# A change to a kernel

A Trainium2 kernel in Tile. Each change is traced through the code before it is run; then its result is given, and at the end why.

## The inputs

The reference program's inputs, by name, type and shape:

~~~text
x: float32 [4, 512, 256]
ctx_1024: float32 [4, 1024, 256]
mask_1x1xSxS2_ik0: int32 [1, 1, 512, 1024]
L0_attn_w_qkv: float32 [256, 3072]
L0_attn_w_o: float32 [1024, 256]
L0_attn_log_p: float32 [16, 1, 1]
L0_attn_log_a: float32 [16, 1, 1]
L0_attn_w1: float32 [32, 32]
L0_attn_b1: float32 [32]
L0_attn_w2: float32 [32, 16]
L0_attn_b2: float32 [16]
L0_xattn_Wq: float32 [256, 256]
L0_xattn_Wk: float32 [256, 256]
L0_xattn_Wv: float32 [256, 256]
L0_xattn_Wo: float32 [256, 256]
L0_xattn_bo: float32 [256]
L0_ffn_Wq: float32 [256, 512]
L0_ffn_Wk: float32 [256, 512]
L0_ffn_Ws: float32 [256, 40]
L0_ffn_Wd: float32 [256, 40]
L0_ffn_Wv: float32 [5, 256, 64]
L0_ffn_Wo: float32 [5, 64, 256]
L1_attn_W_qkv: float32 [768, 256]
L1_attn_W_o: float32 [256, 256]
L1_xattn_w_q: float32 [256, 256]
L1_xattn_b_q: float32 [256]
L1_xattn_w_k: float32 [256, 256]
L1_xattn_b_k: float32 [256]
L1_xattn_w_v: float32 [256, 256]
L1_xattn_b_v: float32 [256]
L1_xattn_w_o: float32 [256, 256]
L1_xattn_b_o: float32 [256]
L1_ffn_gate_w: float32 [32, 256]
L1_ffn_gate_bias: float32 [32]
L1_ffn_w_gate: float32 [32, 128, 256]
L1_ffn_w_up: float32 [32, 128, 256]
L1_ffn_w_down: float32 [32, 256, 128]
L1_ffn_sh_gate: float32 [256, 256]
L1_ffn_sh_up: float32 [256, 256]
L1_ffn_sh_down: float32 [256, 256]
~~~

## The kernel

This version passes the check below. Parts that the changes do not touch are left out, as marked.

~~~python
from contextlib import ExitStack
import numpy as np
import concourse.bass as bass
import concourse.tile as tile
from concourse import mybir
from concourse.masks import make_identity
F32 = mybir.dt.float32
BF16 = mybir.dt.bfloat16
I32 = mybir.dt.int32
AF = mybir.ActivationFunctionType
ALU = mybir.AluOpType
AX = mybir.AxisListType
PSUM = bass.MemoryType.PSUM
P = 128
B, S, D = 4, 512, 256
NT = B * S // P
TB = S // P
SC = 1024
H = 16
FH, FE, FD = 8, 5, 64
E, NX = 32, 34
EPS = 1e-5
BIG = -float(2 ** 30)
NEG = -1e30
class Ctx:
    pass
def t_(pool, shape, dtype, tag, bufs=None):
    return pool.tile(list(shape), dtype, name=tag, tag=tag, bufs=bufs)
def moments(k, work, b):
    nc = k.nc
    mv = t_(work, [P, TB, 2], F32, "ln_mv", 2)
    rstd = t_(work, [P, TB], F32, "ln_rstd", 2)
    def tile_(i):
        st = t_(work, [P, 6], F32, "ln_st", 2)
        nc.vector.bn_stats(out=st, in_=k.x[:, b * TB + i, :])
        nc.vector.bn_aggr(out=mv[:, i, :], in_=st)
    def root():
        nc.vector.tensor_scalar(rstd, mv[:, :, 1], EPS, None, ALU.add)
        nc.gpsimd.tensor_tensor(rstd, rstd, k.mhalf[:, 0:TB], ALU.pow)
    return mv, rstd, [lambda i=i: tile_(i) for i in range(TB)] + [root]
def normed(k, work, b, mv, rstd):
    xn = t_(work, [P, TB, D], F32, "ln_xn", 1)
    for i in range(TB):
        k.nc.vector.tensor_scalar(
            xn[:, i], k.x[:, b * TB + i, :], mv[:, i, 0:1], rstd[:, i : i + 1],
            ALU.subtract, ALU.mult,
        )
    return xn
def transposed(k, xn, xnT, i):
    tp = k.ps()
    for c in range(2):
        k.nc.tensor.transpose(tp[:, c * P : (c + 1) * P], xn[:, i, c * P : (c + 1) * P], k.ident)
    k.nc.scalar.copy(
        xnT[:, :, i * P : (i + 1) * P], tp[:, 0:256].rearrange("p (c t) -> p c t", c=2)
    )
def layernorm_T(k, work, b, xnT):
    mv, rstd, units = moments(k, work, b)
    for u in units:
        u()
    xn = normed(k, work, b, mv, rstd)
    for i in range(TB):
        transposed(k, xn, xnT, i)
def proj(k, out, lhsT, rhs, start=True, stop=True):
    for c in range(2):
        k.nc.tensor.matmul(
            out, lhsT=lhsT(c), rhs=rhs(c), start=start and c == 0, stop=stop and c == 1
        )
def add_to_x(k, tok, y):
    k.nc.vector.tensor_tensor(k.x[:, tok, :], k.x[:, tok, :], y, ALU.add)
def l0_attn(k, a):
    nc = k.nc
    with ExitStack() as ctx:
        wp = ctx.enter_context(k.tc.tile_pool(name="a0_w", bufs=1))
        work = ctx.enter_context(k.tc.tile_pool(name="a0_work", bufs=1))
        dp = ctx.enter_context(k.tc.tile_pool(name="a0_dram", bufs=1, space=bass.MemoryType.DRAM))
        hpp = ctx.enter_context(k.tc.tile_pool(name="a0_hp", bufs=1, space=PSUM))
        ring = ctx.enter_context(k.tc.tile_pool(name="a0_ring", bufs=6, space=PSUM))
# ... lines 78 to 107 left out
        xnTs, scr, sts, shifts, hds = {}, {}, {}, {}, {}
        def norm(b):
            xnTs[b] = t_(work, [P, 2, S], F32, "xnT", 1)
            layernorm_T(k, work, b, xnTs[b])
        def turned(b, side, g):
            w = t_(work, [P, 2, 2, P], F32, "wqk", 3)
            nc.sync.dma_start(out=w, in_=a["l0a_wqk"][:, side, g])
            xnT = xnTs[b]
            tc_ = t_(work, [P, 2, S], F32, "rope_c", 1)
            ts_ = t_(work, [P, 2, S], F32, "rope_s", 1)
            for half in range(2):
                ps = k.ps()
                proj(k, ps, lambda c: w[:, half, c, :], lambda c: xnT[:, c, :])
                nc.vector.tensor_tensor(tc_[:, half], ps, cs[:, 0, :], ALU.mult)
                nc.vector.tensor_tensor(ts_[:, half], ps, cs[:, 1, :], ALU.mult)
            nc.gpsimd.tensor_tensor(qk[:, side, 0, g, :], tc_[:, 0], ts_[:, 1], ALU.subtract)
            nc.gpsimd.tensor_tensor(qk[:, side, 1, g, :], tc_[:, 1], ts_[:, 0], ALU.add)
        def values(b, i, n):
            ps = k.ps()
            proj(
                k, ps, lambda c: xnTs[b][:, c, i * P : (i + 1) * P],
                lambda c: wv[:, c, n * 512 : (n + 1) * 512],
            )
            nc.scalar.copy(v[:, i, n * 512 : (n + 1) * 512], ps)
# ... lines 132 to 157 left out
        def fetch(b, ib):
            n = (ib + 1) * P
            of = scr.pop((b, ib)).rearrange("(q g i) h j -> q (i h) g j", q=4, g=4)
            sts[b, ib] = []
            for q in range(4):
                st = t_(work, [P, 4, S - P + P * (ib % 2)], F32, f"st{ib % 2}", 4)
                nc.sync.dma_start(out=st[:, :, :n], in_=of[q])
                sts[b, ib].append(st)
        def hidden(b, ib, g):
            n = ib * P + 8 * g + 8
            s = sts[b, ib][g // 4][:, g % 4, :]
            hp = t_(hpp, [P, 2, 512], F32, "hp")
            for half in range(2):
                rows = slice(half * 64, half * 64 + 64)
                nc.tensor.matmul(hp[:, half, :n], lhsT=w1s[rows], rhs=s[rows, :n], start=True, stop=True)
            hd = hds[b, ib, g] = t_(work, [P, 2, S], F32, "hd", 2)
            nc.vector.tensor_tensor(hd[:, :, :n], hp[:, :, :n], hk[:, :, S - n :], ALU.add)
            nc.scalar.activation(hd[:, :, :n], hd[:, :, :n], AF.Gelu)
            nc.gpsimd.tensor_tensor(s[:, :n], s[:, :n], kerm[:, S - n :], ALU.add)
# ... lines 177 to 192 left out
        def softmax(b, ib, half):
            shift = shifts.pop((b, ib, half))
            den = t_(work, [P, 8], F32, "den", 2)
            for j in range(8):
                g = half * 8 + j
                n = ib * P + 8 * g + 8
                s = sts[b, ib][g // 4][:, g % 4, :]
                nc.scalar.activation(
                    s[:, :n], s[:, :n], AF.Exp, bias=shift[:, j : j + 1], accum_out=den[:, j : j + 1]
                )
                if g < 15:
                    nc.gpsimd.memset(s[:, n : (ib + 1) * P], 0.0)
            nc.vector.reciprocal(den, den)
            for j in range(8):
                g = half * 8 + j
                n = ib * P + 8 * g + 8
                s = sts[b, ib][g // 4][:, g % 4, :]
                nc.gpsimd.tensor_scalar(s[:, :n], s[:, :n], den[:, j : j + 1], None, ALU.mult)
# ... lines 211 to 236 left out
                        lhsT=v[:, jb, h * 64 : h * 64 + 64], rhs=pj[:, h, :], start=True, stop=True,
                    )
            if jb == 0:
                nc.scalar.copy(oT, op)
            else:
                nc.vector.tensor_tensor(oT, op, oT, ALU.add)
        def rows(b, ib):
            oT = oTs.pop((b, ib))
            sts.pop((b, ib))
            y = k.ps()
            for c in range(8):
                nc.tensor.matmul(
                    y[:, :D], lhsT=oT[:, c, :], rhs=wo[:, c, :], start=c == 0, stop=c == 7
                )
            add_to_x(k, b * TB + ib, y[:, :D])
        def begin_list(b):
            out = [(1.5, lambda: norm(b))]
            return out + [(3.6, lambda s=s, g=g: turned(b, s, g)) for g in range(4) for s in range(2)]
        def value_list(b):
            return [(1.8, lambda i=i, n=n: values(b, i, n)) for i in range(TB) for n in range(2)]
        def score_list(b, ib):
            ng = (4, 2, 1, 1)[ib]
            return [
                (0.45 * (ib + 1) * ng, lambda g=g: scores(b, ib, g, ng)) for g in range(0, 4, ng)
            ]
        def output_list(b, ib, hf):
            out = []
            for jb in range(ib + 1):
                out += [(1.5, lambda jb=jb: turn(b, ib, hf, jb)), (1.5, lambda jb=jb: output(b, ib, hf, jb))]
            for i in range(1, len(out) - 1, 2):
                out[i], out[i + 1] = out[i + 1], out[i]
            if hf:
                out.append((3.5, lambda: rows(b, ib)))
            return out
        with k.tc.manual_schedule(
            engines={mybir.EngineType.PE, mybir.EngineType.Activation}
        ):
            for _, f in begin_list(0) + score_list(0, 0) + score_list(0, 1) + value_list(0):
                f()
            fetch(0, 0)
            first, free, last = [], [], None
            for t, (b, ib) in enumerate(blocks):
                if t + 2 < len(blocks):
                    nb, ni = blocks[t + 2]
                    if ni == 0:
                        free += begin_list(nb)
                    free += score_list(nb, ni)
                fetched = t + 1 == len(blocks)
                gap = 2.6 + 8 * (0.35 + 0.13 * (ib + 1))
                before, due = None, 0.0
                for g in range(16):
                    hidden(b, ib, g)
                    if g == 1 and last:
                        softmax(*last, 1)
                    if g == 9:
                        softmax(b, ib, 0)
                    if g == 4 and last:
                        first += output_list(*last, 1)
                        if ib == 0:
                            first += value_list(b)
                    if g == 5:
                        before = len(first)
                    if g == 13:
                        first += output_list(b, ib, 0)
                    rest = sum(x for x, _ in first + free)
                    if g < 4 and last:
                        rest += 3.0 * blocks[t - 1][1] + 6.5 + 14.0 * (ib == 0)
                    if g < 13:
                        rest += 3.0 * (ib + 1)
                    share = max(1.0, (rest - 14.0 - (0, 2, 1)[(g < 4) + (g < 12)] * 7.0) / (16 - g))
                    due = min(due, 0.0) + (share + 6.0 if g in (3, 11) else share)
                    while due > 0.0 and (free or first):
                        x, f = first.pop(0) if first else free.pop(0)
                        if before:
                            before -= 1
                        f()
                        due -= x
                    if g == 12:
                        while before:
                            first.pop(0)[1]()
                            before -= 1
                    if before == 0 and not fetched:
                        fetch(*blocks[t + 1])
                        fetched = True
                    if g:
                        refined(b, ib, g - 1)
                refined(b, ib, 15)
                last = (b, ib)
            softmax(*last, 1)
            for _, f in first + free + output_list(*last, 1):
                f()
NORM = 2 * TB + 2
class Part:
    def __init__(self, prep, nk, y_rows, causal=False, masked=None):
        self.prep, self.nk, self.y_rows, self.causal, self.masked = prep, nk, y_rows, causal, masked
def heads16(k, work, parts, first, more=()):
    nc = k.nc
    ng = 4 * len(parts)
    part = lambda g: parts[min(g, ng - 1) // 4]
    size = lambda g: part(g).nk // P
    plain = not any(p.causal or p.masked for p in parts)
    late = 1 if plain else 2
    start = [0]
    for g in range(ng):
        start.append(start[-1] + size(g))
    seq = [(g, s) for g in range(ng) for s in range(size(g))]
    total = len(seq)
    slots, pos, ptr = [], {}, 0
    for t in range(total):
        lead = size(seq[min(t + 3, total - 1)][0]) + 2
        while ptr < min(t + lead, total):
            slots.append((None, ptr))
            ptr += 1
        pos[t] = len(slots)
        slots.append((t, ptr if ptr < total else None))
        ptr += ptr < total
    at_first = {u: i for i, (_, u) in enumerate(slots) if u is not None}
    def slot(t):
        return pos[0] + t if t < 0 else pos[t] if t < total else pos[total - 1] + t - total + 1
    batch, mx, q2s, pts, avs, uns, ons, oTs = {}, {}, {}, {}, {}, {}, {}, {}
    def on_pe(g, h):
        return part(g).masked is not None and h >= 2
    def step(t, u, heads):
        pa, pb = {}, {}
        if t:
            g, kb = t
            this = part(g)
            kT, c = batch[g // 4][1], g % 4
            q0 = kb * P if this.causal else 0
            w = S - q0
            if t not in pts:
                pts[t] = t_(work, [P, 4, 512], F32, "pT", 3)
            pT = pts[t]
        if u:
            ug, s = u
            other = part(ug)
            nh = other.nk // 512
            uqT, ukT = batch[ug // 4][:2]
            uc = ug % 4
            qb, kh = ((1, 0, 3, 2)[s], 0) if other.causal else divmod(s, nh)
            uw = (qb + 1) * P if other.causal else 512
            if ug not in mx:
                mx[ug] = t_(work, [P, TB, nh, 4], F32, f"mx{nh}", 3)
        for h in heads:
            if t:
                pa[h] = k.ps()
            if u:
                pb[(h + 2) % 4] = k.ps()
        for h in heads:
            if t:
                rows = slice(h * 32, h * 32 + 32)
                nc.tensor.matmul(
                    pa[h][:, :w], lhsT=kT[rows, c, kb * P : (kb + 1) * P], rhs=q2s[g][rows, q0:],
                    start=True, stop=not on_pe(g, h), tile_position=(h * 32, 0),
                )
            if u:
                r = (h + 2) % 4
                rows = slice(r * 32, r * 32 + 32)
                nc.tensor.matmul(
                    pb[r][:, :uw], lhsT=uqT[rows, uc, qb * P : (qb + 1) * P],
                    rhs=ukT[rows, uc, kh * 512 : kh * 512 + uw],
                    start=True, stop=True, tile_position=(r * 32, 0),
                )
        for h in pa:
            if on_pe(g, h):
                nc.tensor.matmul(
                    pa[h], lhsT=k.identb, rhs=this.masked["mask_kT"][:, kb, :], start=False,
                    stop=True,
                )
        for h in pa:
            nc.scalar.activation(pT[:, h, :w], pa[h][:, :w], AF.Exp)
        if t and this.causal:
            block = pT[:, heads[0] : heads[-1] + 1, 0:P]
            nc.gpsimd.affine_select(
                out=block, in_=block, compare_op=ALU.is_ge, fill=0.0, base=0,
                pattern=[[0, len(heads)], [1, P]], channel_multiplier=-1,
            )
        if t and this.masked and heads[-1] == 3:
            nc.vector.tensor_tensor(
                pT[:, 0:2], pT[:, 0:2],
                this.masked["keep_kT"][:, kb, :].unsqueeze(1).to_broadcast([P, 2, 512]), ALU.min,
            )
        for r in pb:
# ... lines 420 to 428 left out
            nc.vector.tensor_tensor_reduce(
                out=junk[:, :uw], in0=pb[r][:, :uw], in1=mask,
                scale=1.0, scalar=-3.0e38, op0=ALU.add, op1=ALU.max, accum_out=to,
            )
    def lowest(g):
        m = mx.pop(g)
        if part(g).nk > 512:
            m2 = t_(work, [P, TB, 4], F32, "m2", 2)
            nc.vector.tensor_tensor(m2, m[:, :, 0, :], m[:, :, 1, :], ALU.max)
        else:
            m2 = m[:, :, 0, :]
        nc.vector.tensor_scalar(k.m4[g % 2][:, :, :, 16], m2, -1.0, None, ALU.mult)
    def fold(g):
        tp = k.ps()
        for qb in range(TB):
            nc.tensor.transpose(
                tp[:, qb * P : (qb + 1) * P], k.m4[g % 2][:, qb].rearrange("p h e -> p (h e)"),
                k.ident,
            )
        q2s[g] = t_(work, [P, S], F32, "q2", 2)
        nc.vector.tensor_tensor(q2s[g], tp, batch[g // 4][0][:, g % 4, :], ALU.add)
    def output(g, kb):
        v, c = batch[g // 4][2], g % 4
        nkb = size(g)
        q0 = kb * P if part(g).causal else 0
        pT = pts.pop((g, kb))
        if kb == 0:
            avs[g] = t_(k.avp, [P, 512], F32, "av")
        for h in range(4):
            nc.tensor.matmul(
                avs[g][h * 32 : h * 32 + 32, q0:],
                lhsT=v[:, kb, (c * 4 + h) * 32 : (c * 4 + h) * 32 + 32],
                rhs=pT[:, h, : S - q0], start=kb == 0, stop=kb == nkb - 1,
                tile_position=(0, h * 32),
            )
        if kb == nkb - 1:
            uns[g] = t_(work, [P, 512], F32, "un", 1)
            nc.scalar.copy(uns[g], avs.pop(g))
    def divide(g):
        un = uns.pop(g)
        tp = k.ps()
        for qb in range(TB):
            nc.tensor.transpose(tp[:, qb * P : (qb + 1) * P], un[:, qb * P : (qb + 1) * P], k.ident)
        tp = tp.rearrange("p (q h e) -> p q h e", q=TB, h=4)
        rec = t_(work, [P, TB, 4, 1], F32, "rec", 2)
        nc.vector.reciprocal(rec, tp[:, :, :, 16:17])
        if g % 2 == 0:
            ons[g // 2] = t_(work, [P, TB, 8, 16], F32, "on", 1)
        nc.vector.tensor_tensor(
            ons[g // 2][:, :, g % 2 * 4 : g % 2 * 4 + 4, :], tp[:, :, :, 0:16],
            rec.to_broadcast([P, TB, 4, 16]), ALU.mult,
        )
    def turn(g):
        b, c = g // 4, g % 4 // 2
        on = ons.pop(g // 2)
        tp = k.ps()
        for qb in range(TB):
            nc.tensor.transpose(
                tp[:, qb * P : (qb + 1) * P], on[:, qb].rearrange("p h e -> p (h e)"), k.ident
            )
        if c == 0:
            oTs[b] = t_(work, [P, 2, S], F32, "oT", 1)
        nc.scalar.copy(oTs[b][:, c, :], tp)
    def rows(j, i):
        parts[j].y_rows(i, oTs[j][:, :, i * P : (i + 1) * P])
    todo = {}
    def at(i, f, *x):
        todo.setdefault(i, []).append((f, x))
    def begin(j):
        qT, kT, v, units = parts[j].prep()
        batch[j] = qT, kT, v
        return units
    ET = mybir.EngineType
    with k.tc.manual_schedule(engines={ET.PE, ET.DVE, ET.Pool, ET.SP}):
        units = begin(0)
        for u in units[:first]:
            u()
        units = units[first:]
        for i, u in enumerate(units):
            at(i * (pos[0] - 2) // len(units), u)
        for g in range(ng):
            end = slot(start[g + 1] + late)
            at(slot(start[g] - 3), lowest, g)
            at(slot(start[g] - 2), fold, g)
            at(end, divide, g)
            if g % 2:
                at(end + 1, turn, g)
            if g % 4 == 3:
                for i in range(TB):
                    at(end + 2 + i // (1 if size(g) > 4 else 2), rows, g // 4, i)
        for j in range(1, len(parts)):
            i0 = at_first[start[4 * j - 4]] + 1
            i1 = slot(start[4 * j - 4]) + 1
            i2 = at_first[start[4 * j]] - (4 if parts[j].causal else 2)
            def divide_up(j=j, i0=i0, i1=i1, i2=i2):
                units = begin(j)
                for i, u in enumerate(units[:NORM]):
                    at(i0 + i * (i1 - i0) // NORM, u)
                for i, u in enumerate(units[NORM:]):
                    at(i1 + i * (i2 - i1) // (len(units) - NORM), u)
            at(i0 - 1, divide_up)
        for i, u in enumerate(more):
            at(pos[0] + 2 + i * (total - size(0)) // len(more), u)
        for i in range(len(slots) + late + 6):
            t, u = slots[i] if i < len(slots) else (None, None)
            this = seq[t] if t is not None else None
            ahead = seq[u] if u is not None else None
            both = this and ahead
            if this or ahead:
                step(this, ahead, (0, 1) if both else (0, 1, 2, 3))
            done = t - late if t is not None else i - len(slots) + total - late
            if (t is not None or i >= len(slots)) and 0 <= done < total:
                output(*seq[done])
            if both:
                step(this, ahead, (2, 3))
            for f, x in todo.pop(i, ()):
                f(*x)
def pools16(k, ctx, name):
    wp = ctx.enter_context(k.tc.tile_pool(name=name + "_w", bufs=1))
    work = ctx.enter_context(k.tc.tile_pool(name=name + "_work", bufs=1))
    ring = ctx.enter_context(k.tc.tile_pool(name=name + "_ring", bufs=7, space=PSUM))
    k.avp = ctx.enter_context(k.tc.tile_pool(name=name + "_av", bufs=1, space=PSUM))
    k.ps = lambda: t_(ring, [P, 512], F32, "ps")
    return wp, work
def padded(k, wp, nk, a):
    nc = k.nc
    k.m4, bufs = [], []
    for i in range(2):
        k.m4.append(t_(wp, [P, TB, 4, 32], F32, f"m4_{i}"))
        bufs.append((
            t_(wp, [P, 4, S], F32, f"qT{i}"), t_(wp, [P, 4, nk], F32, f"kT{i}"),
            t_(wp, [P, nk // P, 512], F32, f"v{i}"),
        ))
    def preset(i, lo=0, hi=nk):
        qT, kT, v = bufs[i]
        ve = v[:, lo // P : hi // P].rearrange("p b (h e) -> p (b h) e", e=32)
        if i == lo == 0:
            for m4 in k.m4:
                nc.gpsimd.memset(m4, 0.0)
        nc.gpsimd.memset(kT[:, :, lo:hi], 0.0)
        for h in range(4):
            r = h * 32 + 16
            nc.sync.dma_start(out=kT[r : r + 1, :, lo:hi], in_=a["ones"][:, :, lo:hi])
        if lo == 0:
            nc.gpsimd.memset(qT, 0.0)
        nc.gpsimd.memset(ve[:, :, 17:32], 0.0)
        nc.gpsimd.memset(ve[:, :, 16:17], 1.0)
    return bufs, preset
def spread(k, to, of, rows=((0, 0, 16),), eng=None):
    to = to.rearrange("p (c j) n -> p j c n", j=2)
    for h in range(8):
        for a, b, n in rows:
            r = h % 4 * 32 + a
            (eng or k.nc.sync).dma_start(
                out=to[r : r + n, h // 4], in_=of[h * 16 + b : h * 16 + b + n]
            )
def pools(k, ctx, name):
    wp = ctx.enter_context(k.tc.tile_pool(name=name + "_w", bufs=1))
    work = ctx.enter_context(k.tc.tile_pool(name=name + "_work", bufs=1))
    k.big = ctx.enter_context(k.tc.tile_pool(name=name + "_big", bufs=2, space=PSUM))
    k.small = ctx.enter_context(k.tc.tile_pool(name=name + "_small", bufs=2, space=PSUM))
    k.ps = lambda: t_(k.small, [P, 512], F32, "small")
    return wp, work
def load(k, wp, a, name, dtype=F32, eng=None, tag=None):
    w = t_(wp, a[name].shape, dtype, tag or name)
    (eng or k.nc.sync).dma_start(out=w, in_=a[name])
    return w
def l0_xattn(k, a):
    with ExitStack() as ctx:
        wp, work = pools16(k, ctx, "l0x")
        bufs, preset = padded(k, wp, SC, a)
        k.masked, more = masks(k, work, a)
        parts = cross(k, a, "l0x_", wp, work, bufs, preset)
        heads16(k, work, parts, 23, more=more)
def l1_heads(k, a):
    with ExitStack() as ctx:
        wp, work = pools16(k, ctx, "l1")
        bufs, preset = padded(k, wp, SC, a)
        parts = causal(k, a, wp, work, bufs, preset)
        parts += cross(k, a, "l1x_", wp, work, bufs, None, k.masked)
        heads16(k, work, parts, 19)
def cross(k, a, pre, wp, work, bufs, preset, masked=None):
    nc = k.nc
    if True:
        rest = {}
        def fetch(*names):
            for n in names:
                if n == "keep_kT":
                    of = t_(wp, [P, 2560], F32, "held").bitcast(BF16)[:, : SC // P * S]
                    rest[n] = of.rearrange("p (b q) -> p b q", b=SC // P)
                else:
                    rest[n] = t_(wp, masked[n].shape, masked[n].dtype, n)
                nc.sync.dma_start(out=rest[n], in_=masked[n])
        def later():
            for n in ("wk", "wq", "bqk", "wo", "bo", "wv") + ("bv",) * (masked is not None):
                rest[n] = load(k, wp, a, pre + n, tag="l1_wv" if masked and n == "wv" else None)
            if masked:
                fetch("scale", "mask_q")
            else:
                rest["scale"] = t_(wp, [P, S], F32, "scale")
                nc.gpsimd.memset(rest["scale"], 0.25)
        def bias():
            wo = rest["wo"]
            bvb = t_(work, [P, 2, P], F32, "un", 1)
            nc.vector.tensor_copy(bvb, rest["bv"].unsqueeze(2).to_broadcast([P, 2, P]))
            ps = k.ps()
            proj(k, ps[:, :D], lambda c: bvb[:, c, :], lambda c: wo[:, c, :])
            nc.vector.tensor_tensor(rest["bo"], ps[:, :D], rest["bo"], ALU.add)
        def prep(b):
            cT = t_(work, [P, 2, SC], F32, "cT", 1)
            nc.sync.dma_start(out=cT, in_=a["ctxT"][:, b])
            if b == 0:
                later()
            xnT = t_(work, [P, 2, S], F32, "xnT", 1)
            qT, kT, v = bufs[b % 2]
            xs = {}
            mv, rstd, stats = moments(k, work, b)
            def norm():
                if b == 0 and masked:
                    bias()
                xs[0] = normed(k, work, b, mv, rstd)
                xb = k.x[:, b * TB : (b + 1) * TB, :]
                nc.gpsimd.tensor_tensor(xb, xb, rest["bo"].unsqueeze(1).to_broadcast([P, TB, D]), ALU.add)
            def keys(c, n):
                if n == c == 0:
                    xs["k"] = t_(work, [P, 2, SC], F32, "stage", 1)
                cols = slice(n * 256, (n + 1) * 256)
                ps = k.ps()
                proj(
                    k, ps[:, :256], lambda i: rest["wk"][:, i, c * P : (c + 1) * P],
                    lambda i: cT[:, i, cols],
                )
                nc.scalar.activation(
                    xs["k"][:, c, cols], ps[:, :256], AF.Identity, bias=rest["bqk"][:, 2 + c : 3 + c]
                )
                if c and n == SC // 256 - 1:
                    spread(k, kT, xs["k"])
            def values(kb):
                ps = k.ps()
                proj(
                    k, ps[:, :D], lambda i: cT[:, i, kb * P : (kb + 1) * P], lambda i: rest["wv"][:, i, :]
                )
                nc.scalar.copy(
                    v[:, kb, :].rearrange("p (h e) -> p h e", e=32)[:, :, 0:16],
                    ps[:, :D].rearrange("p (h e) -> p h e", e=16),
                )
            def queries(c, n):
                if n == c == 0:
                    xs["q"] = t_(work, [P, 2, S], F32, "stage", 1)
                cols = slice(n * 256, (n + 1) * 256)
                ps = k.ps()
                proj(
                    k, ps[:, :256], lambda i: rest["wq"][:, i, c * P : (c + 1) * P],
                    lambda i: xnT[:, i, cols],
                )
                nc.vector.scalar_tensor_tensor(
                    xs["q"][:, c, cols], ps[:, :256], rest["bqk"][:, c : c + 1], rest["scale"][:, cols],
                    ALU.add, ALU.mult,
                )
                if c and n:
                    spread(k, qT, xs["q"])
                    if masked and b == 0:
                        fetch("mask_kT", "keep_kT")
            turns = [norm] + [lambda i=i: transposed(k, xs[0], xnT, i) for i in range(TB)]
            presets = [lambda: preset(b)] * (b < 2 and preset is not None)
            ks = [lambda c=c, n=n: keys(c, n) for c in range(2) for n in range(SC // 256)]
            if b or masked:
                units = stats + turns + presets + ks
            else:
                units = stats + presets + ks + turns
            units += [lambda c=c, n=n: queries(c, n) for c in range(2) for n in range(2)]
            units += [lambda kb=kb: values(kb) for kb in range(SC // P)]
            return qT, kT, v, units
        def y_rows(b, i, oT):
            y = k.ps()
            proj(k, y[:, :D], lambda c: oT[:, c, :], lambda c: rest["wo"][:, c, :])
            add_to_x(k, b * TB + i, y[:, :D])
        return [
            Part(
                lambda b=b: prep(b), SC, lambda i, oT, b=b: y_rows(b, i, oT),
                masked=rest if masked else None,
            )
            for b in range(B)
        ]
def masks(k, work, a):
    nc = k.nc
    mask_q = t_(k.dp, [P, TB, SC], BF16, "mask_q")
    mask_kT = t_(k.dp, [P, SC // P, S], BF16, "mask_kT")
    keep_kT = t_(k.dp, [P, SC // P, S], BF16, "keep_kT")
    scale = t_(k.dp, [P, S], F32, "scale")
    zero_kT = t_(work, [P, SC // P, S], BF16, "zero_kT", 1)
    big = t_(work, [P, 1, S], BF16, "big", 1)
    held = {}
    def load_(name, i):
        held["mi", i] = t_(work, [P, SC], I32, "mi", 2)
        of = a[name][:, i, :] if name == "mask_q" else a[name][:, 2 * i : 2 * i + 2, :]
        nc.sync.dma_start(out=held["mi", i], in_=of)
    def zeros_q(i):
        m = held["m", i] = t_(work, [P, SC], BF16, "mb", 3)
        nc.gpsimd.tensor_scalar(m, held["mi", i], 0.0, None, ALU.is_equal)
    def none(i):
        n = held["n", i] = t_(work, [P, 1], F32, "none", 2)
        nc.vector.tensor_reduce(n, held["m", i], AX.X, ALU.min)
        nc.vector.tensor_scalar(n, n, -BIG, BIG, ALU.mult, ALU.add)
    def big_q(i):
        nc.gpsimd.tensor_scalar(held["m", i], held["m", i], held["n", i], None, ALU.mult)
    def store_q(i):
        nc.sync.dma_start(out=mask_q[:, i, :], in_=held["m", i])
    def zeros_k(i):
        nc.gpsimd.tensor_scalar(
            zero_kT[:, 2 * i : 2 * i + 2, :].rearrange("p a b -> p (a b)"), held["mi", i], 0.0,
            None, ALU.is_equal,
        )
    def scales():
        ones = t_(work, [P, P], BF16, "ones", 1)
        nc.vector.memset(ones, 1.0)
        ps = k.ps()
        for i in range(SC // P):
            nc.tensor.matmul(
                ps, lhsT=ones, rhs=zero_kT[:, i, :], start=i == 0, stop=i == SC // P - 1
            )
        sc = held["sc"] = t_(work, [P, S], F32, "sc", 1)
        nc.vector.tensor_scalar(sc, ps, SC - 0.5, 0.25, ALU.is_lt, ALU.mult)
        nc.vector.tensor_scalar(big[:, 0, :], sc, 4.0 * BIG, None, ALU.mult)
    def big_k(i):
        m, u = held["m", i], held["u", i] = [t_(work, [P, 2, S], BF16, "mb", 3) for _ in range(2)]
        nc.gpsimd.tensor_tensor(
            m, zero_kT[:, 2 * i : 2 * i + 2, :], big.to_broadcast([P, 2, S]), ALU.mult
        )
        nc.gpsimd.tensor_scalar(u, m, -0.5, 3.0e38, ALU.is_ge, ALU.mult)
    def store_k(i):
        nc.sync.dma_start(out=mask_kT[:, 2 * i : 2 * i + 2, :], in_=held["m", i])
        nc.sync.dma_start(out=keep_kT[:, 2 * i : 2 * i + 2, :], in_=held["u", i])
    units = []
    for i in range(TB):
        units += [lambda i=i: load_("mask_q", i), lambda i=i: zeros_q(i), lambda i=i: none(i)]
        units += [lambda i=i: big_q(i), lambda i=i: store_q(i)]
    for i in range(TB):
        units += [lambda i=i: load_("mask_kT", i), lambda i=i: zeros_k(i)]
    units += [scales, lambda: nc.sync.dma_start(out=scale, in_=held["sc"])]
    for i in range(TB):
        units += [lambda i=i: big_k(i), lambda i=i: store_k(i)]
    return dict(scale=scale, mask_q=mask_q, mask_kT=mask_kT, keep_kT=keep_kT), units
def causal(k, a, wp, work, bufs, preset):
    nc = k.nc
    if True:
        wv = load(k, wp, a, "l1a_wv", tag="l1_wv")
        wo = load(k, wp, a, "l1a_wo")
        both = t_(wp, [P, 2560], F32, "held")
        wqk = both[:, :1024].rearrange("p (i s n) -> p i s n", i=2, s=2)
        tab = both[:, 1024:].rearrange("p (i n) -> p i n", i=3)
        nc.sync.dma_start(out=wqk, in_=a["l1a_wqk"])
        nc.sync.dma_start(out=tab, in_=a["l1a_tab"])
        def prep(b):
            xnT = t_(work, [P, 2, S], F32, "xnT", 1)
            qT, kT, v = bufs[b % 2]
            xs = {}
            mv, rstd, stats = moments(k, work, b)
            def norm():
                xs[0] = normed(k, work, b, mv, rstd)
            def turned(side, half):
                if half == 0:
                    xs["s", side] = t_(work, [P, 2, 2, S], F32, ("stage", "cT")[side], 1)
                st = xs["s", side]
                ps = k.ps()
                proj(
                    k, ps, lambda i: wqk[:, i, side, half * P : (half + 1) * P],
                    lambda i: xnT[:, i, :],
                )
                for own, n in (0, 0), (1, 1 + half):
                    nc.vector.scalar_tensor_tensor(
                        st[:, own, half ^ own], ps, (0.25, 1.0)[side], tab[:, n], ALU.mult, ALU.mult
                    )
            def store(side):
                st = xs["s", side]
                way = xs["w", side] = t_(k.dp, [4, 2, 8, 4, S], F32, "way", 4)
                for half in range(2):
                    nc.gpsimd.tensor_tensor(st[:, 0, half], st[:, 0, half], st[:, 1, half], ALU.add)
                    nc.sync.dma_start(
                        out=way[:, half].rearrange("j i g n -> j (i g) n"), in_=st[:, 0, half]
                    )
            def fetch(side):
                for j in range(4):
                    nc.sync.dma_start(
                        out=(qT, kT)[side][j * 32 : j * 32 + 16, :, 0:S],
                        in_=xs["w", side][j].rearrange("h i g n -> (h i) g n"),
                    )
            def values(i):
                ps = k.ps()
                proj(
                    k, ps[:, :D], lambda c: xnT[:, c, i * P : (i + 1) * P], lambda c: wv[:, c, :]
                )
                nc.scalar.copy(
                    v[:, i, :].rearrange("p (h e) -> p h e", e=32)[:, :, 0:16],
                    ps[:, :D].rearrange("p (h e) -> p h e", e=16),
                )
            units = stats + [norm]
            units += [lambda: preset(b, 0, S)] * (b < 2)
            units += [lambda i=i: transposed(k, xs[0], xnT, i) for i in range(TB)]
            for side in range(2):
                units += [lambda s=side, c=c: turned(s, c) for c in range(2)]
                units += [lambda s=side: store(s)]
            units += [lambda s=side: fetch(s) for side in range(2)]
            units += [lambda i=i: values(i) for i in range(TB)]
            units += [lambda: preset(b, S, SC)] * (b < 2)
            return qT, kT, v, units
        def y_rows(b, i, oT):
            y = k.ps()
            proj(k, y[:, :D], lambda c: oT[:, c, :], lambda c: wo[:, c, :])
            add_to_x(k, b * TB + i, y[:, :D])
        return [
            Part(lambda b=b: prep(b), S, lambda i, oT, b=b: y_rows(b, i, oT), causal=True)
            for b in range(B)
        ]
def top2(k, work, g):
    nc = k.nc
    n = g.shape[1]
    shape = [P, n, FE, FE]
    this, other = g.unsqueeze(3).to_broadcast(shape), g.unsqueeze(2).to_broadcast(shape)
    beats = t_(work, shape, F32, "beats", 2)
    nc.vector.tensor_tensor(beats, other, this, ALU.is_gt)
    ties = t_(work, shape, F32, "ties", 2)
    nc.vector.tensor_tensor(ties, other, this, ALU.is_equal)
    before = k.before5.rearrange("p (a b) -> p a b", a=FE).unsqueeze(1).to_broadcast(shape)
    nc.gpsimd.tensor_tensor(ties, ties, before, ALU.mult)
    nc.gpsimd.tensor_tensor(beats, beats, ties, ALU.add)
    m = t_(work, [P, n, FE], F32, "top2", 2)
    nc.vector.tensor_reduce(m, beats, AX.X, ALU.add)
    nc.vector.tensor_scalar(m, m, 1.5, None, ALU.is_lt)
    return m
def l0_ffn(k, a):
    nc = k.nc
    with ExitStack() as ctx:
        wp, work = pools16(k, ctx, "l0f")
        wqk, wg, wo = (load(k, wp, a, "l0f_" + n) for n in ("wqk", "wg", "wo"))
        k.before5 = load(k, wp, a, "before5")
        batch, prs, dens, pts, avs, uns, os_, zs, zts = ({} for _ in range(9))
        def prep(b):
            xnT = t_(work, [P, 2, S], F32, "xnT", 2)
            qT = t_(work, [P, 4, S], F32, "qT", 2)
            kT = t_(work, [P, 4, S], F32, "kT", 2)
            v = t_(work, [P, TB, FH * FD], F32, "v", 2)
            lg = t_(work, [P, TB * 16, FE], F32, "lg", 2)
            xv = t_(work, [P, TB, FE * FD], F32, "xv", 1)
            sg = t_(work, [P, TB, FH, FE], F32, "sg", 1)
            sel = t_(work, [P, TB * 16, FE], F32, "sel", 2)
            batch[b] = qT, kT, v, sel
            def gates(i):
                ps = k.ps()
                proj(
                    k, ps[:, :400], lambda c: xnT[:, c, i * P : (i + 1) * P], lambda c: wg[:, c, :]
                )
                nc.scalar.copy(
                    lg[:, i * 16 : (i + 1) * 16, :], ps[:, :80].rearrange("p (h e) -> p h e", e=FE)
                )
                nc.scalar.copy(xv[:, i, :], ps[:, 80:400])
            def select():
                nc.scalar.activation(
                    sg.rearrange("p i h e -> p i (h e)"),
                    lg.rearrange("p (i h) e -> p i (h e)", i=TB)[:, :, :40], AF.Sigmoid,
                )
                nc.gpsimd.tensor_copy(sel, top2(k, work, lg))
                nc.gpsimd.tensor_tensor(
                    sg.rearrange("p i h e -> p i (h e)"), sg.rearrange("p i h e -> p i (h e)"),
                    sel.rearrange("p (i h) e -> p i (h e)", i=TB)[:, :, :40], ALU.mult,
                )
            def values(i):
                t = t_(work, [P, FE, FH, FD], F32, "mix", 3)
                for e in range(FE):
                    nc.gpsimd.tensor_tensor(
                        t[:, e],
                        xv[:, i, e * FD : (e + 1) * FD].unsqueeze(1).to_broadcast([P, FH, FD]),
                        sg[:, i, :, e : e + 1].to_broadcast([P, FH, FD]), ALU.mult,
                    )
                nc.gpsimd.tensor_tensor(t[:, 0:2], t[:, 0:2], t[:, 2:4], ALU.add)
                nc.vector.tensor_tensor(t[:, 0], t[:, 0], t[:, 1], ALU.add)
                nc.vector.tensor_tensor(
                    v[:, i, :].rearrange("p (h d) -> p h d", h=FH), t[:, 0], t[:, 4], ALU.add
                )
            def gate():
                for i in range(TB):
                    gates(i)
                select()
                for i in range(TB):
                    values(i)
            def heads(c, side):
                ps = k.ps()
                proj(k, ps, lambda i: wqk[:, i, side, c * P : (c + 1) * P], lambda i: xnT[:, i, :])
                if side == 0:
                    nc.scalar.mul(qT[:, c, :], ps, 0.125)
                else:
                    nc.vector.tensor_copy(kT[:, c, :], ps)
            units = [lambda: layernorm_T(k, work, b, xnT), gate]
            return units + [lambda c=c, s=s: heads(c, s) for c in range(4) for s in range(2)]
        def scores(t, c):
# ... lines 924 to 957 left out
        def output(t, c):
# ... lines 959 to 971 left out
            if c == 3:
                uns[t] = t_(work, [P, 512], F32, "un", 2)
                nc.scalar.copy(uns[t], avs.pop(t))
        def divide(t):
            b, i = divmod(t, TB)
            m = batch[b][3][:, i * 16 + FH : i * 16 + 16, :]
            un = uns.pop(t)
            tp = k.ps()
            for c in range(4):
                nc.tensor.transpose(tp[:, c * P : (c + 1) * P], un[:, c * P : (c + 1) * P], k.ident)
            rec = t_(work, [P, FH, 1], F32, "rec", 2)
            nc.vector.reciprocal(rec[:, :, 0], dens.pop(t))
# ... lines 984 to 998 left out
        def experts(t):
            z = zs.pop(t)
            tp = k.ps()
            for c in range(3):
                n = min(P, FE * FD - c * P)
                nc.tensor.transpose(tp[:n, c * P : (c + 1) * P], z[:, c * P : c * P + n], k.ident)
            zT = zts[t] = t_(work, [P, 3, P], F32, "zT", 2)
            nc.scalar.copy(zT[:, 0:2, :], tp[:, :256].rearrange("p (c t) -> p c t", c=2))
            nc.scalar.copy(zT[:64, 2, :], tp[:64, 256:384])
        def rows(t):
            zT = zts.pop(t)
            y = k.ps()
            for c in range(3):
                n = min(P, FE * FD - c * P)
                nc.tensor.matmul(
                    y[:, :D], lhsT=zT[:n, c, :], rhs=wo[:n, c, :], start=c == 0, stop=c == 2
                )
            add_to_x(k, t, y[:, :D])
        todo = {}
        def at(s, f, *x):
            todo.setdefault(s, []).append((f, x))
# ... lines 1020 to 1028 left out
                def spread(b=b):
                    for i, f in enumerate(prep(b)):
                        at((b - 1) * 16 + 6 + i, f)
# ... lines 1032 to 1044 left out
def l1_ffn(k, a, out):
    nc = k.nc
    ET = mybir.EngineType
    with ExitStack() as ctx:
        wp, work = pools(k, ctx, "l1f")
        accp = ctx.enter_context(k.tc.tile_pool(name="l1f_acc", bufs=1, space=PSUM))
        dp = ctx.enter_context(k.tc.tile_pool(name="l1f_dram", bufs=1, space=bass.MemoryType.DRAM))
        comb = t_(dp, [B, E, S], F32, "comb")
        w = {}
        def fetch(e):
            w[e] = t_(wp, [P, 768], F32, f"w{e}")
            nc.sync.dma_start(out=w[e], in_=a["l1f_w"][e])
        experts = list(range(E, NX)) + list(range(E))
        slots = [(b, e) for b in range(B) for e in experts]
        xnTs, accs, gus, cbs, yTs = {}, {}, {}, {}, {}
        def norm_units(b):
            xnT = xnTs[b] = t_(work, [P, 2, S], F32, "xnT", 2)
            mv, rstd, units = moments(k, work, b)
            xs = {}
            def norm():
                xs[0] = normed(k, work, b, mv, rstd)
            units.append(norm)
            return units + [lambda i=i: transposed(k, xs[0], xnT, i) for i in range(TB)]
        def spread(s):
            b, e = slots[s]
            if e < E:
                cb = cbs[s] = t_(work, [P, S], F32, "cb", 4)
                nc.sync.dma_start(out=cb, in_=comb[b, e : e + 1, :].to_broadcast([P, S]))
        def gate_up(s):
            b, e = slots[s]
            ps = t_(k.big, [P, 2, 512], F32, "big")
            for n in range(2):
                proj(
                    k, ps[:, n, :], lambda c: w[e][:, n * 256 + c * P : n * 256 + c * P + P],
                    lambda c: xnTs[b][:, c, :],
                )
            si = t_(work, [P, 512], F32, "silu", 2)
            nc.scalar.activation(si, ps[:, 0, :], AF.Silu)
            g = gus[s] = t_(work, [P, 512], F32, "gu", 3)
            nc.vector.tensor_tensor(g, ps[:, 1, :], si, ALU.mult)
        def weigh(s):
            if s in cbs:
                nc.gpsimd.tensor_tensor(gus[s], gus[s], cbs.pop(s), ALU.mult)
# ... lines 1088 to 1101 left out
        def y_rows(b, i):
            tp = k.ps()
            for n in range(2):
                nc.tensor.transpose(
                    tp[:, n * P : (n + 1) * P], yTs[b][:, n, i * P : (i + 1) * P], k.ident
                )
            add_to_x(k, b * TB + i, tp[:, :D])
            if i % 2:
                rows = slice(b * TB + i - 1, b * TB + i + 1)
                nc.sync.dma_start(out=out[:, rows], in_=k.x[:, rows])
# ... lines 1112 to 1149 left out
def router(k, work, b, xnT, gw, gb, before8, comb):
    nc = k.nc
    G = 8
    held = {}
    def tile_(name, shape):
        held[name] = t_(work, shape, F32, "r_" + name, 1)
        return held[name]
    def scores():
        ps = k.ps()
        for t in range(TB):
            proj(
                k, ps[:, t * E : (t + 1) * E], lambda c: xnT[:, c, t * P : (t + 1) * P],
                lambda c: gw[:, c, :],
            )
        sc = tile_("sc", [P, TB, E])
        nc.scalar.activation(sc.rearrange("p t e -> p (t e)"), ps[:, : TB * E], AF.Sigmoid)
    def biased():
        sb = tile_("sb", [P, TB, E])
        nc.vector.tensor_tensor(sb, held["sc"], gb.unsqueeze(1).to_broadcast([P, TB, E]), ALU.add)
        held["s4"] = sb.rearrange("p t (g x) -> p (t g) x", x=4)
    def halves():
        s4 = held["s4"]
        nc.vector.tensor_tensor(tile_("hi", [P, TB * G, 2]), s4[:, :, 0:2], s4[:, :, 2:4], ALU.max)
        nc.vector.tensor_tensor(tile_("lo", [P, TB * G, 2]), s4[:, :, 0:2], s4[:, :, 2:4], ALU.min)
    def first():
        hi = held["hi"]
        nc.vector.tensor_tensor(tile_("first", [P, TB * G]), hi[:, :, 0], hi[:, :, 1], ALU.max)
        nc.vector.tensor_tensor(tile_("second", [P, TB * G]), hi[:, :, 0], hi[:, :, 1], ALU.min)
    def second():
        lo, sec = held["lo"], held["second"]
        l1 = tile_("l1", [P, TB * G])
        nc.vector.tensor_tensor(l1, lo[:, :, 0], lo[:, :, 1], ALU.max)
        nc.vector.tensor_tensor(sec, sec, l1, ALU.max)
    def groups():
        gs = tile_("gs", [P, TB, G])
        nc.vector.tensor_tensor(
            gs.rearrange("p t g -> p (t g)"), held["first"], held["second"], ALU.add
        )
    shape = [P, TB, G, G]
    def sides():
        gs = held["gs"]
        return gs.unsqueeze(2).to_broadcast(shape), gs.unsqueeze(3).to_broadcast(shape)
    def beats():
        nc.vector.tensor_tensor(tile_("beats", shape), *sides(), ALU.is_gt)
    def ties():
        nc.vector.tensor_tensor(tile_("ties", shape), *sides(), ALU.is_equal)
    def ties_before():
        before = before8.rearrange("p (a b) -> p a b", a=G).unsqueeze(1).to_broadcast(shape)
        nc.vector.tensor_tensor(held["ties"], held["ties"], before, ALU.mult)
    def beaten():
        nc.vector.tensor_tensor(held["beats"], held["beats"], held["ties"], ALU.add)
    def taken():
        gm = tile_("gm", [P, TB * G, 1])
        nc.vector.tensor_reduce(
            gm[:, :, 0], held["beats"].rearrange("p t a b -> p (t a) b"), AX.X, ALU.add
        )
        nc.vector.tensor_scalar(gm, gm, 3.5, None, ALU.is_lt)
    def masked():
        s4 = held["s4"]
        nc.vector.tensor_tensor(s4, s4, held["gm"].to_broadcast([P, TB * G, 4]), ALU.mult)
    def eight(t):
        if t == 0:
            tile_("rest", [P, TB, E])
        m8 = t_(work, [P, 8], F32, "r_m8", 2)
        nc.vector.max(m8, held["sb"][:, t, :])
        nc.vector.match_replace(
            out=held["rest"][:, t, :], in_to_replace=m8, in_values=held["sb"][:, t, :],
            imm_value=NEG,
        )
    def chosen():
        nc.vector.tensor_tensor(held["rest"], held["rest"], held["sb"], ALU.not_equal)
        nc.vector.tensor_tensor(held["rest"], held["rest"], held["sc"], ALU.mult)
    def total():
        tot = tile_("tot", [P, TB, 1])
        nc.vector.tensor_reduce(tot[:, :, 0], held["rest"], AX.X, ALU.add)
        nc.vector.tensor_scalar(tot, tot, 1e-20, None, ALU.add)
        nc.vector.reciprocal(tot, tot)
    def shares():
        rest = held["rest"]
        nc.vector.tensor_tensor(rest, rest, held["tot"].to_broadcast([P, TB, E]), ALU.mult)
        nc.vector.tensor_scalar(rest, rest, 2.5, None, ALU.mult)
    def turned():
        tp = k.ps()
        for i in range(TB):
            nc.tensor.transpose(tp[:E, i * P : (i + 1) * P], held["rest"][:, i, :], k.ident)
        cT = tile_("cT", [E, S])
        nc.scalar.copy(cT, tp[:E, :])
        nc.sync.dma_start(out=comb[b], in_=cT)
# ... lines 1238 to 1241 left out
def middle(k, a):
    with k.tc.tile_pool(name="masks", bufs=1, space=bass.MemoryType.DRAM) as k.dp:
        l0_xattn(k, a)
        l0_ffn(k, a)
        l1_heads(k, a)
LAYERS = [l0_attn, middle]
def body(tc, a, out, upto=99):
# ... lines 1249 to 1251 left out
    with ExitStack() as ctx:
        const = ctx.enter_context(tc.tile_pool(name="const", bufs=1))
# ... lines 1254 to 1276 left out
def block_diag(w, n):
    r, c = w.shape
    out = np.zeros((n * r, n * c), w.dtype)
    for i in range(n):
        out[i * r : i * r + r, i * c : i * c + c] = w
    return out
def chunks(w):
    return w.reshape(-1, P, w.shape[-1]).transpose(1, 0, 2)
def lay_out(i):
# ... lines 1286 to 1294 left out
    a["l0a_cs"] = np.stack([np.tile(np.cos(ang).T, (4, 1)), np.tile(np.sin(ang).T, (4, 1))], 1)
# ... lines 1296 to 1299 left out
    a["l0a_b1"] = np.tile(i["L0_attn_b1"], 4)[:, None]
    a["l0a_pab"] = np.stack(
        [np.tile(i[n].reshape(-1), 8) for n in ("L0_attn_log_p", "L0_attn_log_a", "L0_attn_b2")], 1
# ... lines 1303 to 1314 left out
    for pre, (name, bq, bk, bo) in pads.items():
# ... lines 1316 to 1318 left out
        a[pre + "bo"] = np.tile(bo[None], (P, 1))
# ... lines 1320 to 1332 left out
    tab = np.tile(np.repeat(np.stack([cos, sin, -sin], 1), 4, 0), (4, 1, 1))
# ... lines 1334 to 1341 left out
    a["before5"] = np.tile(np.tril(np.ones((FE, FE), f), -1).reshape(1, -1), (P, 1))
    a["l1f_gw"] = chunks(i["L1_ffn_gate_w"].T)
    a["l1f_gb"] = np.tile(i["L1_ffn_gate_bias"][None], (P, 1))
    a["l1f_before8"] = np.tile(np.tril(np.ones((8, 8), f), -1).reshape(1, -1), (P, 1))
# ... lines 1346 to 1354 left out
def build(nc, arrays, upto=99):
    a = {
        n: nc.dram_tensor(f"in_{n}", v.shape, mybir.dt.from_np(v.dtype), kind="ExternalInput").ap()
        for n, v in arrays.items()
    }
    out = nc.dram_tensor("out_0", (P, NT, D), F32, kind="ExternalOutput").ap()
    with tile.TileContext(nc) as tc:
        body(tc, a, out, upto)
def kernel(**inputs):
    import concourse.bacc as bacc
    from concourse.bass_utils import run_bass_kernel_spmd
    arrays = lay_out({n: np.asarray(v) for n, v in inputs.items()})
    nc = bacc.Bacc("TRN2", target_bir_lowering=False, num_devices=1)
    build(nc, arrays)
    r = run_bass_kernel_spmd(nc, [{f"in_{n}": v for n, v in arrays.items()}], core_ids=[0])
    y = np.asarray(r.results[0]["out_0"])
    return y.transpose(1, 0, 2).reshape(B, S, D)
~~~

## The check

Each version is built for the chip and then run in the instruction-level simulator with its race detector on. The run must end, and the outputs must be finite and agree with the reference within bounds. A version can fail by a data race, a semaphore race, a deadlock, NaN or inf, wrong values, a read of memory that it has not written, or a refusal by the build. The simulator fills memory that was never written with NaN and refuses most reads of bytes that still belong to an earlier tile. Tile gives a tile its slot at its first write; tiles of one tag take their slots in the order in which the code first writes them, while other ready work may be reordered; a deadlock over slots is found when the kernel is built.

## Change 1, to the kernel above

~~~diff
--- before.py
+++ after.py
@@ -325,7 +325,7 @@
             softmax(*last, 1)
             for _, f in first + free + output_list(*last, 1):
                 f()
-NORM = 2 * TB + 2
+NORM = 2 * TB + 3
 class Part:
     def __init__(self, prep, nk, y_rows, causal=False, masked=None):
         self.prep, self.nk, self.y_rows, self.causal, self.masked = prep, nk, y_rows, causal, masked
@@ -517,7 +517,7 @@
                 for i in range(TB):
                     at(end + 2 + i // (1 if size(g) > 4 else 2), rows, g // 4, i)
         for j in range(1, len(parts)):
-            i0 = at_first[start[4 * j - 4]] + 1
+            i0 = at_first[start[4 * j - 4]] + 1 if j > 1 else pos[0] - 1
             i1 = slot(start[4 * j - 4]) + 1
             i2 = at_first[start[4 * j]] - (4 if parts[j].causal else 2)
             def divide_up(j=j, i0=i0, i1=i1, i2=i2):
@@ -599,14 +599,14 @@
         bufs, preset = padded(k, wp, SC, a)
         k.masked, more = masks(k, work, a)
         parts = cross(k, a, "l0x_", wp, work, bufs, preset)
-        heads16(k, work, parts, 23, more=more)
+        heads16(k, work, parts, 24, more=more)
 def l1_heads(k, a):
     with ExitStack() as ctx:
         wp, work = pools16(k, ctx, "l1")
         bufs, preset = padded(k, wp, SC, a)
         parts = causal(k, a, wp, work, bufs, preset)
         parts += cross(k, a, "l1x_", wp, work, bufs, None, k.masked)
-        heads16(k, work, parts, 19)
+        heads16(k, work, parts, 20)
 def cross(k, a, pre, wp, work, bufs, preset, masked=None):
     nc = k.nc
     if True:
@@ -689,7 +689,7 @@
                     spread(k, qT, xs["q"])
                     if masked and b == 0:
                         fetch("mask_kT", "keep_kT")
-            turns = [norm] + [lambda i=i: transposed(k, xs[0], xnT, i) for i in range(TB)]
+            turns = [norm, lambda: None] + [lambda i=i: transposed(k, xs[0], xnT, i) for i in range(TB)]
             presets = [lambda: preset(b)] * (b < 2 and preset is not None)
             ks = [lambda c=c, n=n: keys(c, n) for c in range(2) for n in range(SC // 256)]
             if b or masked:
@@ -822,7 +822,7 @@
                     v[:, i, :].rearrange("p (h e) -> p h e", e=32)[:, :, 0:16],
                     ps[:, :D].rearrange("p (h e) -> p h e", e=16),
                 )
-            units = stats + [norm]
+            units = stats + [norm, lambda: None]
             units += [lambda: preset(b, 0, S)] * (b < 2)
             units += [lambda i=i: transposed(k, xs[0], xnT, i) for i in range(TB)]
             for side in range(2):
~~~

### Trace

1. The diff, hunk by hunk.
 - `NORM` goes from 10 to 11. It is the count of leading units that `divide_up` spreads over i0..i1.
 - For j = 1, `i0` becomes `pos[0] - 1`. This touches only when part 1's units are emitted.
 - `first` becomes 24 in `l0_xattn` and 20 in `l1_heads`.
 - `turns` in `cross` and `units` in `causal` each gain a `lambda: None` after `norm`. No tile, bank, tag or shape is new; only emission slots move.

2. Do the counts still match?
 - `moments` gives 5 units. `cross` with b or masked: 5 + norm + empty + 4 transposes = 11 = `NORM`.
 - `cross` part 0 unmasked: 5 + 1 preset + 8 keys + 6 turns + 4 queries = 24, leaving the 8 `values`.
 - `causal` part 0: 5 + 2 + 1 preset + 4 transposes + 6 + 2 fetches = 20, leaving 4 `values` and one preset.
 Every cut falls where it fell before.

3. Is j = 1 safe at its new place? The conditional covers the whole sum, so j > 1 keeps its old i0.
 - In l0x, size is 8, lead is 10 and pos[0] = 10. So i0 = 9, i1 = 11, and `divide_up` runs in slot 8. Units 0 to 5 land in slot 9, units 6 to 10 in slot 10.
 - Part 0's `values` occupy slots 0 to 7, so the single "cT" slot is rewritten only after its last reader has been emitted. `keys` of part 1 start at slot 11.
 - In l1, pos[0] = 6: i0 = 5, i1 = 7, `divide_up` runs in slot 4, and part 0's tail is in slots 0 to 3. "xnT" and "ln_xn" are rewritten after their readers.
 Nothing breaks here.

4. What does 11 instead of 10 do to j > 1? Each unit i sits at `i0 + i * (i1 - i0) // NORM`, so some units move one slot earlier. A move matters where a unit takes a one-buffer tag that is live in the head pipeline. In `cross`, `norm` calls `bias()` when `b == 0 and masked`, and that does `bvb = t_(work, [P, 2, P], F32, "un", 1)`. The tag "un" is also that of `uns[g] = t_(work, [P, 512], F32, "un", 1)` in `output`. This is part j = 4 of `l1_heads`.

5. Slots of l1 by hand. Groups 0 to 15 have size 4, so start[g] = 4g. For t up to 60, lead is 6: six slots precede t = 0, then each slot holds (t, t + 6). So pos[t] = t + 6 and at_first[u] = u.
 - For j = 4: start[12] = 48, i0 = 49, i1 = pos[48] + 1 = 55, a width of 6.
 - `norm` is unit 5. Before: 49 + 30 // 10 = 52. After: 49 + 30 // 11 = 51.

6. Who holds "un" in slot 51? `late` is 2, since the parts are causal or masked. Slot 51 has t = 45, done = 43, which is (g = 10, kb = 3). There kb == nkb - 1, so `output` emits `nc.scalar.copy(uns[g], avs.pop(g))`, before the slot's `todo`. `divide(10)` is the reader, at slot(start[11] + 2) = slot(46) = 52.
 - Old order in slot 52: `divide(10)` was registered at set-up, ahead of the units that `divide_up` appends, so its transposes preceded `bias`.
 - New order: `output(10, 3)`, then `bias` in slot 51, then `divide(10)` in slot 52.

7. Could the two still pass each other? `manual_schedule` fixes PE, DVE, Pool and SP to emission order. DVE reaches `nc.vector.tensor_copy(bvb, ...)`, the first write of bvb, and needs the only "un" slot, held by uns[10]. That slot is freed by `divide(10)`'s transposes of `un` on PE. On PE those stand behind `proj(k, ps[:, :D], lambda c: bvb[:, c, :], ...)` in `bias`, which reads bvb. Thus bvb waits for the transposes, the transposes follow the projection, and the projection waits for bvb. The Activation engine is free of the manual order, but tiles of one tag are first written in code order, so uns[10] takes the slot before bvb. The cycle is closed.

8. Remaining places. `fold` and `lowest` keep their slots; "un" has no other user in l0x, where `masked` is None and `bias` is never called. The omitted lines of `step` fall within the mask operand and do not move these units.

9. Weighing. The counts and the j = 1 move hold. The rounding shift puts `bias` between the write and the read of uns[10] on a one-buffer tag, on every schedule that keeps the manual order. The forecast is a slot deadlock in `l1_heads`, found when the kernel is built.

Verdict before the run: it deadlocks (chance of passing: 4 in 100).

### Result

The version deadlocked.

~~~text
DeadlockException: Deadlock detected!
Tile un_19381 (needed by I-19382, InstTensorCopy from kernel.py::633) is waiting for a slot of tag 'un' (without tag= or offset=, a tile's tag is its name) of pool 'l1_work' (bufs=1); all of that tag's slots are held by un_19361.
If the tiles on a line above must be live at the same time, raise bufs= for their tag or give some of them another tag.
  line 1368, in kernel: build(nc, arrays)
  line 1361, in build: with tile.TileContext(nc) as tc:
~~~

## Trying a fix

Steps 6 and 7 found this fault: un_19381 is the `bvb` that I-19382, the `tensor_copy` in `bias`, would write; un_19361 is `uns[10]`, holding the one slot. The repair must emit `bias` after `divide(10)`; the empty unit after `norm`, unit 6, falls in slot 52.

~~~diff
--- before.py
+++ after.py
@@ -645,7 +645,8 @@
             mv, rstd, stats = moments(k, work, b)
             def norm():
+                xs[0] = normed(k, work, b, mv, rstd)
+            def shifted():
                 if b == 0 and masked:
                     bias()
-                xs[0] = normed(k, work, b, mv, rstd)
                 xb = k.x[:, b * TB : (b + 1) * TB, :]
                 nc.gpsimd.tensor_tensor(xb, xb, rest["bo"].unsqueeze(1).to_broadcast([P, TB, D]), ALU.add)
@@ -690,5 +691,5 @@
                     if masked and b == 0:
                         fetch("mask_kT", "keep_kT")
-            turns = [norm, lambda: None] + [lambda i=i: transposed(k, xs[0], xnT, i) for i in range(TB)]
+            turns = [norm, shifted] + [lambda i=i: transposed(k, xs[0], xnT, i) for i in range(TB)]
             presets = [lambda: preset(b)] * (b < 2 and preset is not None)
             ks = [lambda c=c, n=n: keys(c, n) for c in range(2) for n in range(SC // 256)]
~~~

Unit 6 sits at 49 + 36 // 11 = 52, behind `divide(10)` registered at set-up; `output(11, 3)` rewrites "un" only in slot 55. `norm` keeps its slot, `bo` is still added after `bias` and after `normed` reads x, and all counts hold. No memory is added. The risk is the later x update in every `cross` part, or a second fault hidden behind the deadlock; neither shows in the printed lines. Chance of passing: 90 in 100.

The patched version passed the check.

The pass confirms that emitting `bias` in slot 52 removes the cycle; the patched version was not run on a chip. The patch cures the fault. "The repair must emit `bias` after `divide(10)`" is too strong: a slot in memory of its own for `bvb`, if it fits, or an emission of `bias` after `divide(9)` and before `output(10, 3)` would also break the wait. Given up is the empty unit of `cross`, which now carries the x update; `causal` keeps its own.

## Why change 1 failed

Tiles of one tag with one buffer take the slot in code order, and an engine under `manual_schedule` runs in code order. The last use of the slot's previous tile must therefore not wait, through an engine's order or through data, for the first write of the new tile. The message confirms the wait for the slot; the order on PE that closes the cycle comes from the printed code.

In the kernel before the change `bias` and `divide(10)` both fell in slot 52, and `divide(10)`, registered at set-up, ran before the appended unit, so the slot was free.

On a chip. The build stops while the instructions are being ordered, so no program exists and nothing reaches a chip.

The trace in hindsight. Steps 4 to 7 decided it, and their slot numbers agree with a recount.

Step 8 is false in "the omitted lines of `step` fall within the mask operand": those lines are not printed, but the code after them uses `junk`, `mask` and `to`, which no printed line of `heads16` sets, so they hold more than the mask. That was a guess; the verdict did not rest on it.

The patched version keeps the later start for j = 1 and passes, which agrees with step 3; the unit counts in step 2 agree with the printed lists.

To carry over. When a change moves units between emission slots under a manual engine order, recompute each moved unit's slot and check, for each tag it writes, that the uses which free the tag's slot do not wait, through an engine's order or through data, for the new tile.
